# A change to a kernel

A Trainium2 kernel in raw Bass. Each change is traced through the code before it is run; then its result is given, and at the end why.

## The inputs

From the reference program:

~~~python
kernel_name = 'mk_flamingo_gated_d2_seqx_r4_c56b54'
~~~

The reference program's inputs, by name, type and shape:

~~~text
x: float32 [16, 112, 256]
ctx_768: float32 [16, 375, 192]
mask_BxS2_bk0: bool [16, 375]
g_xattn: float32 [2]
g_ffn: float32 [2]
L0_xattn_ln_x_g: float32 [192]
L0_xattn_ln_x_b: float32 [192]
L0_xattn_ln_l_g: float32 [256]
L0_xattn_ln_l_b: float32 [256]
L0_xattn_qn_g: float32 [64]
L0_xattn_kn_g: float32 [64]
L0_xattn_Wq: float32 [256, 256]
L0_xattn_Wkv: float32 [512, 192]
L0_xattn_Wlkv: float32 [512, 256]
L0_xattn_Wo: float32 [256, 256]
L0_xattn_bo: float32 [256]
L0_ffn_gate_query: float32 [16, 256]
L0_ffn_log_temp: float32 []
L0_ffn_w1: float32 [16, 256, 1024]
L0_ffn_b1: float32 [16, 1024]
L0_ffn_w2: float32 [16, 1024, 256]
L0_ffn_b2: float32 [16, 256]
L1_xattn_Wq: float32 [256, 256]
L1_xattn_bq: float32 [256]
L1_xattn_Wk: float32 [192, 256]
L1_xattn_bk: float32 [256]
L1_xattn_Wv: float32 [192, 256]
L1_xattn_bv: float32 [256]
L1_xattn_Wo: float32 [256, 256]
L1_xattn_bo: float32 [256]
L1_ffn_attn_norm_w: float32 [256]
L1_ffn_ffn_norm_w: float32 [256]
L1_ffn_wq: float32 [256, 256]
L1_ffn_wk: float32 [256, 256]
L1_ffn_wv: float32 [256, 256]
L1_ffn_wo: float32 [256, 256]
L1_ffn_router_w: float32 [256, 8]
L1_ffn_w1: float32 [8, 256, 512]
L1_ffn_w3: float32 [8, 256, 512]
L1_ffn_w2: float32 [8, 512, 256]
L1_ffn_freqs_cis: float32 [512, 16]
~~~

## The kernel

This version passes the check below. Parts that the changes do not touch are left out, as marked.

~~~python
from contextlib import ExitStack
import concourse.bass as bass
from concourse import mybir
F32 = mybir.dt.float32
F16 = mybir.dt.float16
U8 = mybir.dt.uint8
ALU = mybir.AluOpType
ACT = mybir.ActivationFunctionType
AX = mybir.AxisListType
B, S, D = 16, 112, 256
C, CD = 375, 192
CT, CP = 3, 125
CF = CD // 2
DC = D // 128
# ... lines 15 to 17 left out
PAD = 32
HG = 128 // PAD
E0, F0, CAP = 16, 1024, 64
SINKHORN = 6
E1, F1, TOP = 8, 512, 2
# ... lines 23 to 27 left out
COLS, ROWS = {}, {}
# ... lines 29 to 38 left out
    shape = list(ap.shape)
    shape[axis] = n
    return ap.broadcast_to(shape)
class Chain:
    def __init__(self, eng, sem, base=0):
        self.eng, self.sem, self.base, self.n = eng, sem, base, 0
# ... lines 45 to 48 left out
class Core:
    def __init__(self, nc, inputs, out):
        self.nc, self.inp, self.out = nc, inputs, out
        self.stack, self.ctx_stack = ExitStack(), ExitStack()
# ... lines 53 to 57 left out
    def col(self, name, c=0, n=1, parts=128):
        at = COLS[name][0] + c
        return self.cols[0:parts, at:at + n]
    def row(self, name, c=0, n=None, parts=S):
        at, width = ROWS[name]
        return self.rows[0:parts, at + c:at + c + (width - c if n is None else n)]
class Stage:
    def __init__(self, core, name):
        self.core, self.nc, self.name, self.stack = core, core.nc, name, ExitStack()
# ... lines 67 to 71 left out
    def sb(self, name, shape, dt=F32):
        return self.stack.enter_context(self.nc.sbuf_tensor(f"{self.name}_{name}", shape, dt))
    def bank(self, name, dt=F32, cols=512):
        return self.stack.enter_context(self.nc.psum_tensor(f"{self.name}_{name}", [128, cols], dt))
    def sem(self, name):
        self.core.spent.append(self.nc.alloc_semaphore(name=f"{self.name}_{name}"))
        return self.core.spent[-1]
    def block(self):
        return self.stack.enter_context(self.nc.Block())
def load_stage(core):
    nc, inp = core.nc, core.inp
    def keep(name, shape, dt=F32):
# ... lines 84 to 131 stand in the diff
                step(dve.scalar_tensor_tensor(out=dev[:], in0=dev[:], scalar=0.25, in1=dev[:],
                                              op0=ALU.mult, op1=ALU.mult))
                step(dve.tensor_tensor(tmp[:], raw[:, :, 2], raw[:, :, 5], ALU.add))
                step(dve.scalar_tensor_tensor(out=dev[:], in0=tmp[:], scalar=1.0 / n, in1=dev[:],
                                              op0=ALU.mult, op1=ALU.add))
                dve.tensor_scalar(var_eps, dev[:], LN_EPS, None, ALU.add).then_inc(var_ready, 1)
            @block.gpsimd
            def _(pool):
                pool.wait_ge(var_ready, 1)
                pool.tensor_tensor(rstd, var_eps, core.half[0:parts, 0:tiles], ALU.pow)
# ... lines 142 to 170 left out
def l0_xattn_stage(core):
    nc, inp = core.nc, core.inp
# ... lines 173 to 180 stand in the diff
        masks = st.sb("masks", [S, B, C], U8)
        maskadd = st.sb("maskadd", [S, 2, KEYS0])
        bo = st.sb("bo", [S, D])
        gq = st.sb("gq", [128, 1])
        cn = st.sb("cn", [CP, CT, CD])
# ... lines 186 to 208 left out
        (weights_in, dve_step, ready_once, mask_ready, cn_ready, trans_written, cT_ready, xT_ready, proj_written,
         kv_ready, sq_ready, ss_ready, rr_ready, kqn_ready, kT_written, kT_ready, qT_ready, score_written,
         scores_ready, probs_ready, pT_written, pT_ready, out_written, heads_ready, headsT_written,
         headsT_ready, wo_written, x_updated, held) = (st.sem(n) for n in
            "weights_in dve_step ready_once mask_ready cn_ready trans_written cT_ready xT_ready proj_written "
# ... lines 214 to 228 stand in the diff
                dve.wait_ge(weights_in, 64)
                step(dve.tensor_scalar(xve[:], xve[:], -LN_EPS, None, ALU.add))
                step(dve.tensor_tensor(xve[:], xve[:], xrstd[:], ALU.mult))
                step(dve.tensor_tensor(xve[:], xve[:], xrstd[:], ALU.mult))
                dve.tensor_scalar(xve[:], xve[:], LN_EPS, None, ALU.add).then_inc(ready_once, 1)
                dve.tensor_scalar(gq[:], core.col("qn_g"), HD0 ** -0.5, None, ALU.mult).then_inc(ready_once, 1)
# ... lines 235 to 240 left out
                def one_round(b, k, on):
                    n, m = b + 1, 1 - k
                    for part, what, j in XA0_ORDER:
# ... lines 244 to 310 left out
                        if what == "wo":
                            dve.wait_ge(wo_written, b)
                            dve.scalar_tensor_tensor(out=add[:], in0=outb[0:S, 0:D], scalar=core.gate[0:S, 0:1],
                                                     in1=bo[:], op0=ALU.mult, op1=ALU.add).then_inc(x_updated, 1)
# ... lines 315 to 320 stand in the diff
                pool.wait_ge(ready_once, 1)
                pool.tensor_tensor(xve[:], xve[:], core.half[0:S, 0:B], ALU.pow).then_inc(ready_once, 1)
                with pool.Fori(0, B) as b:
                    pool.wait_ge(ss_ready, 4 * b + 2)
                    pool.tensor_tensor(rrc[:], ssc[:], core.half[0:CP, 0:CT * H0], ALU.pow).then_inc(rr_ready, 1)
                    pool.wait_ge(ss_ready, 4 * b + 4)
                    pool.tensor_tensor(rrl[:], ssl[:], core.half[0:S, 0:2 * H0], ALU.pow).then_inc(rr_ready, 1)
# ... lines 328 to 375 left out
            def _(pe):
# ... lines 377 to 379 left out
                def one_round(b, k, on):
                    n, m = b + 1, 1 - k
                    for part, what, j in XA0_ORDER:
# ... lines 383 to 462 left out
                        if what == "wo":
                            pe.wait_ge(headsT_ready, b)
                            for c in range(DC):
                                last = pe.matmul(outb[0:S, 0:D], headsT[:, c, :], wo[:, c, :], start=(c == 0),
# ... lines 467 to 472 stand in the diff
    HALF = BE // 2
    core.norm_hi = keep("norm_hi", [S, B, D], F16)
# ... lines 475 to 483 stand in the diff
        invt = st.sb("invt", [S, 1])
        t = st.sb("t", [S, BE])
# ... lines 486 to 500 left out
        by_token2 = st.bank("by_token2")
        (loaded, dve_step, normed, split, xT_written, xT_ready, logits_written, t_ready, row_ready, row_written,
# ... lines 503 to 513 stand in the diff
                    for k in range(2):
                        xb = core.x[:, bass.ds(2 * i + k, 1), :].rearrange("p a c -> p (a c)")
                        hi = core.norm_hi[:, bass.ds(2 * i + k, 1), :].rearrange("p a c -> p (a c)")
                        lo = core.norm_lo[:, bass.ds(2 * i + k, 1), :].rearrange("p a c -> p (a c)")
                        dve.wait_ge(xT_written, 2 * i + k + 1)
                        dve.tensor_scalar(xn[:, k, :], xb, mean[:, bass.ds(2 * i + k, 1)],
                                          rstd[:, bass.ds(2 * i + k, 1)], ALU.subtract, ALU.mult).then_inc(normed, 1)
# ... lines 521 to 576 left out
            def _(act):
                act.activation(invt[:], core.row("log_temp"), ACT.Exp, scale=-1.0).then_inc(tscale, 1)
                with act.Fori(0, B // 2) as i:
                    for k in range(2):
                        act.wait_ge(xT_written, 2 * i + k + 3)
                        act.activation(xT[:, k, :], xTb[k][:, 0:DC * S], ACT.Copy).then_inc(xT_ready, 1)
                with act.Fori(0, SINKHORN) as i:
                    act.wait_ge(t_ready, 2 * i + 2)
                    act.activation(e[:], t[:], ACT.Exp).then_inc(e_ready, 1)
                    act.wait_ge(s_ready, 2 * i + 1)
                    act.activation(ln[:], s[:], ACT.Ln).then_inc(l_ready, 1)
                    act.wait_ge(row_ready, 3 * i + 2)
                    act.activation(v[:], u[:], ACT.Exp).then_inc(e_ready, 1)
                    act.wait_ge(s_ready, 2 * i + 2)
                    act.activation(ul[:], us[:], ACT.Ln).then_inc(l_ready, 1)
                act.wait_ge(row_ready, 3 * SINKHORN)
                act.activation(aff[:], u[:], ACT.Exp).then_inc(aff_ready, 1)
# ... lines 594 to 632 left out
def experts0_stage(core, keep):
    nc, inp = core.nc, core.inp
    FC = F0 // 128
    SLOTS = B * CAP
    NH = SLOTS // 512
    SEQH = B // NH
# ... lines 639 to 648 stand in the diff
        iota = st.sb("iota16", [S, CAP])
        pickT = st.sb("pickT", [128, NT * S], F16)
        identh = st.sb("identh", [S, S], F16)
        xT = st.sb("xT", [128, 2, DC, SLOTS], F16)
        h = st.sb("h", [128, 2, 512])
        hh = st.sb("hh", [128, 2, FC, SLOTS], F16)
        yf = st.sb("yf", [128, 2, D])
        y = st.sb("y", [128, 2, 2, D], F16)
        gat = [st.bank("gat0"), st.bank("gat1")]
        hid = [st.bank("hid0"), st.bank("hid1")]
# ... lines 659 to 698 stand in the diff
                dve.tensor_copy(iota[:], core.row("iota")).then_inc(const, 1)
                dve.wait_ge(const, 2)
                dve.sem_inc(x_updated, B + 2)
                dve.sem_inc(lo_ready, 2)
                dve.sem_inc(yf_ready, 2)
                dve.sem_inc(ylo_ready, 2)
                def choose(e):
                    at = core.place[:].rearrange("p (b e) -> p b e", e=E0)[:, :, bass.ds(e, 1)]
# ... lines 707 to 713 left out
                def one_expert(e, k, another):
                    for j in range(NJ):
                        f, n = j % FC, j // FC
                        at = slice(n * 512, (n + 1) * 512)
# ... lines 718 to 725 left out
                    for t in range(NT + 1):
# ... lines 727 to 731 left out
                        if t >= 1:
                            for q in range(2):
                                b = 2 * (t - 1) + q
                                dve.wait_ge(sc_written, B * e + b + 4)
                                dve.scalar_tensor_tensor(
                                    out=core.x[:, b, :], in0=sc[q][0:S, 0:D],
                                    scalar=core.gates[:, bass.ds(b * E0 + e, 1)], in1=core.x[:, b, :],
                                    op0=ALU.mult, op1=ALU.add).then_inc(x_updated, 1)
                        if t < NT:
                            dve.wait_ge(yhi_ready, NT * e + t + 1)
                            dve.tensor_tensor(y[:, t % 2, 1, :], yf[:, t % 2, :], y[:, t % 2, 0, :], ALU.subtract)\
# ... lines 743 to 748 stand in the diff
                each_expert(dve, E0, one_expert)
            @block.scalar
            def _(act):
                act.sem_inc(h_ready, 2)
                def gathered(e, g):
                    act.wait_ge(gat_written, G * e + g + 1)
# ... lines 755 to 761 stand in the diff
                        act.wait_ge(hid_written, NJ * e + j + 1)
                        act.wait_ge(lo_ready, NJ * e + j + 1)
                        act.activation(h[:, j % 2, :], hid[j % 2][:], ACT.Gelu_apprx_tanh, bias=b1[:, k, f:f + 1])\
                            .then_inc(h_ready, 1)
                        act.wait_ge(h_ready, NJ * e + j + 3)
                        act.activation(hh[:, 0, f, at], h[:, j % 2, :], ACT.Copy).then_inc(hi_ready, 1)
                    for t in range(NT):
                        act.wait_ge(yf_ready, NT * e + t + 3)
                        act.wait_ge(sc_written, B * e + 2 * t + 1)
                        act.activation(y[:, t % 2, 0, :], yf[:, t % 2, :], ACT.Copy).then_inc(yhi_ready, 1)
                        if another and t < G and t % 2 == 0:
                            gathered(e + 1, t)
                for g in range(0, G, 2):
                    gathered(0, g)
                each_expert(act, E0, one_expert)
            @block.tensor
            def _(pe):
# ... lines 779 to 781 left out
                def gather(e, g):
                    src = (core.norm_hi, core.norm_lo)[g // (DC * NH)]
                    c, n = g // NH % DC, g % NH
                    if g == 0:
                        pe.wait_ge(pick_ready, e + 1)
                    if g >= 2:
                        pe.wait_ge((xT0_ready, xT1_ready)[g % 2], G // 2 * e + g // 2)
                    for b in range(SEQH):
                        last = pe.matmul(gat[g % 2][:, b * CAP:(b + 1) * CAP],
                                         src[:, n * SEQH + b, c * 128:(c + 1) * 128],
# ... lines 792 to 798 stand in the diff
                        if j == FC:
                            pe.wait_ge(xT1_ready, G // 2 * (e + 1))
# ... lines 801 to 859 left out
def l1_xattn_stage(core, keep):
    nc, inp = core.nc, core.inp
    NC = H1 // HG
    VW = HD1 + 1
# ... lines 864 to 870 stand in the diff
        wo = st.sb("wo", [128, DC, D])
        bo, bq = st.sb("bo", [S, D]), st.sb("bq", [S, D])
        identh = st.sb("identh", [S, S], F16)
        cx = st.sb("cx", [CP, CT, CD])
# ... lines 875 to 897 left out
        maxb = [st.bank("max0"), st.bank("max1")]
# ... lines 899 to 920 stand in the diff
                      .then_inc(cx_in, 16)
            @block.gpsimd
            def _(pool):
                def lows(b):
                    for h in range(H1):
                        pool.wait_ge(ph_ready, H1 * b + h + 1)
                        after(pool, pv_written, H1 * b + h + 1 - NP)
                        pool.tensor_tensor(pl[:, h % NP, :], pT[:, h % NP, :], ph[:, h % NP, :], ALU.subtract)\
                            .then_inc(pl_ready, 1)
                lows(0)
                with pool.Fori(1, B) as b:
                    lows(b)
            @block.vector
            def _(dve):
                dve.tensor_scalar(bo[:], core.row("bo1"), core.gate[0:S, 1:2], None, ALU.mult).then_inc(const, 1)
                dve.tensor_scalar(bq[:], core.row("bq1"), HD1 ** -0.5, None, ALU.mult).then_inc(const, 1)
                dve.tensor_copy(identh[:], core.ident[0:S, 0:S]).then_inc(const, 1)
                dve.memset(q2[:], 0.0).then_inc(const, 1)
# ... lines 939 to 945 stand in the diff
                def normalise(b, half):
# ... lines 947 to 958 left out
                def one_round(b, k, heads_on, front_on, tail_on):
                    n, m = b + 1, 1 - k
                    on = {"H": heads_on, "F": front_on, "T": tail_on}
                    for part, what, j in XA1_ORDER:
# ... lines 963 to 970 left out
                        if what == "wo":
                            xb = core.x[:, bass.ds(b - 1, 1), :].rearrange("p a c -> p (a c)")
                            dve.wait_ge(wo_written, b)
                            dve.scalar_tensor_tensor(out=add[:], in0=mix[0:S, 0:D], scalar=core.gate[0:S, 1:2],
# ... lines 975 to 980 stand in the diff
                            dve.tensor_scalar(xn[:], xb, mean[:, bass.ds(n, 1)], rstd[:, bass.ds(n, 1)],
                                              ALU.subtract, ALU.mult).then_inc(normed, 1)
                            for c in range(2):
                                dve.wait_ge(cT_ready, 2 * n + c + 1)
                                dve.tensor_tensor(cT[:, c, 1, :], front[c][0:CF, 0:C], cT[:, c, 0, :], ALU.subtract)\
                                   .then_inc(cTl_ready, 1)
# ... lines 987 to 1023 left out
            def _(act):
                act.wait_ge(const, 6)
                def one_round(b, k, heads_on, front_on, tail_on):
                    n, m = b + 1, 1 - k
                    on = {"H": heads_on, "F": front_on, "T": tail_on}
                    for part, what, j in XA1_ORDER:
# ... lines 1030 to 1054 left out
                        if what == "q2T":
                            at, par = (b, k) if j else (n, m)
# ... lines 1057 to 1064 left out
                        if what == "v":
# ... lines 1066 to 1068 left out
                            act.wait_ge(v_step, 2 * (CT * n + j) + 1)
# ... lines 1070 to 1072 left out
                rounds(act, one_round, 0, B)
            @block.tensor
# ... lines 1075 to 1081 stand in the diff
                    n, m = b + 1, 1 - k
                    on = {"H": heads_on, "F": front_on, "T": tail_on}
                    for part, what, j in XA1_ORDER:
                        if not on[part]:
                            continue
                        if what == "st":
# ... lines 1088 to 1090 left out
                            for t in range(CT):
                                o, at = stb[j % 2][0:CP, t * S:(t + 1) * S], slice(t * CP, (t + 1) * CP)
# ... lines 1093 to 1097 left out
                        if what == "pv":
# ... lines 1099 to 1106 left out
                            at = [slice(t * S, (t + 1) * S) for t in range(CT)]
# ... lines 1108 to 1194 left out
                        if what == "max":
# ... lines 1196 to 1199 left out
                            for h in (2 * j, 2 * j + 1):
                                r = PAD * (h % HG)
                                after(pe, top_ready, H1 * n + h - 1)
# ... lines 1203 to 1208 stand in the diff
    ("H", "pv", 1), ("H", "pt", 2), ("F", "qkT", 1), ("T", "router", 0), ("H", "pv", 2), ("H", "pt", 3),
    ("H", "pv", 3), ("H", "out", 0),
]
def l1_self_attn_stage(core, keep):
    nc, inp = core.nc, core.inp
    NC = H1 // HG
# ... lines 1215 to 1223 stand in the diff
        router = st.sb("router", [128, DC, E1])
        freqs = st.sb("freqs", [S, HD1])
        cosr, sinr = st.sb("cosr", [S, HD1]), st.sb("sinr", [S, HD1])
        causal = st.sb("causal", [S, S])
# ... lines 1228 to 1248 left out
        (loaded, ready_once, n_ready, xr_ready, xT_written, xT_ready, qk_written, qk_step, qk_ready, v_written,
         v_ready, qkT_written, qkT_ready, score_written, sm_ready, top_ready, probs_ready, pT_written, pT_ready,
         out_written, heads_ready, headsT_written, headsT_ready, wo_written, h_ready, hss_ready, hrr_ready, hn_ready,
         hnT_written, hTf_ready, hTh_ready, router_written, dve_step, hT_kept, held) = (st.sem(n) for n in
            "loaded ready_once n_ready xr_ready xT_written xT_ready qk_written qk_step qk_ready v_written "
# ... lines 1254 to 1267 stand in the diff
                dve.wait_ge(loaded, 96)
                pair = lambda a: a[:].rearrange("p (k two) -> p k two", two=2)
                cos, sin = pair(freqs)[:, :, 0:1], pair(freqs)[:, :, 1:2]
                step(dve.tensor_copy(pair(cosr), cos.broadcast_to([S, HD1 // 2, 2])))
# ... lines 1272 to 1279 left out
                def one_round(b, k, heads_on, front_on, tail_on):
                    n = b + 1
                    on = {"H": heads_on, "F": front_on, "T": tail_on}
                    for part, what, j in SA_ORDER:
                        if not on[part]:
                            continue
                        if what == "norm":
                            xb = core.x[:, bass.ds(n, 1), :].rearrange("p a c -> p (a c)")
# ... lines 1288 to 1349 left out
                        if what == "router":
# ... lines 1351 to 1354 left out
                            dve.tensor_tensor(lo, hTf[:], hi, ALU.subtract).then_inc(hT_kept, 1)
                            dve.wait_ge(router_written, b)
                            dve.tensor_scalar(core.logits[:, bass.ds(b - 1, 1), :].rearrange("p a e -> p (a e)"),
                                              pm[0:S, 0:E1], 1.0, None, ALU.mult).then_inc(hT_kept, 1)
                rounds(dve, one_round, 0, B)
            @block.gpsimd
# ... lines 1361 to 1366 stand in the diff
            @block.scalar
            def _(act):
# ... lines 1369 to 1487 left out
def experts1_stage(core, keep):
    nc, inp = core.nc, core.inp
    FC = F1 // 128
    SEQ = 4
    NB = B // SEQ
    W = SEQ * S
    NJ = FC * NB
    with Stage(core, "ex1") as st:
# ... lines 1496 to 1539 stand in the diff
                dve.sem_inc(p_ready, 2)
                dve.sem_inc(pl_ready, 2)
                step = Chain(dve, dve_step)
                step(dve.tensor_reduce(mx[:], core.logits[:], AX.X, ALU.max))
                dve.tensor_tensor(l2[:], core.logits[:], widen(mx[:], 2, E1), ALU.subtract).then_inc(diff_ready, 1)
# ... lines 1545 to 1591 left out
            def _(act):
                act.sem_inc(g_ready, 2)
                act.wait_ge(diff_ready, 1)
                act.activation(combine[:], l2[:], ACT.Exp).then_inc(exp_ready, 1)
                with act.Fori(0, E1 // 2) as i:
                    for k in range(2):
                        e = 2 * i + k
                        def silu(j):
                            act.wait_ge(u_written, NJ * e + j + 1)
                            act.wait_ge(p_ready, NJ * e + j + 1)
                            act.activation(g[:, j % 2, :], ub[j % 2][:, 0:W], ACT.Silu).then_inc(g_ready, 1)
                        silu(0)
                        for j in range(NJ):
                            if j + 1 < NJ:
                                silu(j + 1)
                            f, n = j % FC, j // FC
                            act.wait_ge(p_ready, NJ * e + j + 3)
                            act.activation(ph[:, 0, f, n * W:(n + 1) * W], p[:, j % 2, :], ACT.Copy)\
                               .then_inc(ph_ready, 1)
            @block.tensor
            def _(pe):
                three = ((0, 0), (0, 1), (1, 0))
# ... lines 1614 to 1620 stand in the diff
                            for m, banks, ready, written in ((0, ub, g_ready, u_written), (1, zb, p_ready, z_written)):
                                pe.wait_ge(ready, NJ * e + j + 1)
                                for q, (c, a, z) in enumerate(terms):
                                    last = pe.matmul(banks[j % 2][:, 0:W],
                                                     w[m][:, k, a, c * F1 + f * 128:c * F1 + (f + 1) * 128],
# ... lines 1626 to 1637 left out
def build(nc, inputs, out):
    core = Core(nc, inputs, out)
    with core.stack:
# ... lines 1641 to 1643 left out
        for stages in ((routing_stage, experts0_stage), (l1_xattn_stage,), (l1_self_attn_stage, experts1_stage)):
            with ExitStack() as kept:
                def keep(name, shape, dt=F32):
                    return kept.enter_context(nc.sbuf_tensor(name, shape, dt))
# ... lines 1648 to 1654 left out
        def _(sp):
            sp.dma_start(core.out.rearrange("b s d -> s b d"), core.x[:]).then_inc(core.stored, 16)
            sp.wait_ge(core.stored, 16)
# ... lines 1658 to 1718 left out
~~~

## The check

Each version is built for the chip and then run in the instruction-level simulator with its race detector on. The run must end, and the outputs must be finite and agree with the reference within bounds. A version can fail by a data race, a semaphore race, a deadlock, NaN or inf, wrong values, a read of memory that it has not written, or a refusal by the build. The simulator fills memory that was never written with NaN and refuses most reads of bytes that still belong to an earlier tile.

## Change 1, to the kernel above

~~~diff
--- before.py
+++ after.py
@@ -84,48 +84,64 @@
         return core.stack.enter_context(nc.sbuf_tensor(name, shape, dt))
     core.stored = core.stack.enter_context(nc.semaphore("stored"))
     core.x = keep("x_tokens", [S, B, D])
+    core.x_sums = keep("x_sums", [S, B, 6])
     core.ident = keep("ident", [128, 128])
     core.cols = keep("cols", [128, NCOLS])
     core.rows = keep("rows", [128, NROWS])
     core.half = keep("minus_half", [128, 64])
     core.gate = keep("gate_tanh", [128, 4])
     core.ctx = core.ctx_stack.enter_context(nc.sbuf_tensor("ctx_tokens", [CP, B * CT, CD], F32))
+    core.ctx_sums = core.ctx_stack.enter_context(nc.sbuf_tensor("ctx_sums", [CP, B * CT, 6], F32))
+    PARTS = 4
+    SEQ = B // PARTS
     with Stage(core, "load") as st:
-        loaded = st.sem("loaded")
+        loaded, x_in = st.sem("loaded"), st.sem("x_in")
+        ctx_in = [st.sem(f"ctx_in{n}") for n in range(PARTS)]
         with nc.Block() as block:
             @block.sync
             def _(sp):
-                sp.dma_start(core.x[:], inp["x"].rearrange("b s d -> s b d")).then_inc(loaded, 16)
+                sp.dma_start(core.x[:], inp["x"].rearrange("b s d -> s b d")).then_inc(x_in, 16)
+                for n in range(PARTS):
+                    sp.dma_start(core.ctx[:, n * SEQ * CT:(n + 1) * SEQ * CT, :].rearrange("p (b t) d -> p b t d", t=CT),
+                                 inp["ctx"][n * SEQ:(n + 1) * SEQ, :, :].rearrange("b (t p) d -> p b t d", p=CP))\
+                      .then_inc(ctx_in[n], 16)
                 sp.dma_start(core.ident[:], inp["ident"]).then_inc(loaded, 16)
                 sp.dma_start(core.cols[:], inp["cols"]).then_inc(loaded, 16)
                 sp.dma_start(core.rows[:], inp["rows"].broadcast_to([128, NROWS])).then_inc(loaded, 16)
-                sp.dma_start(core.ctx[:].rearrange("p (b t) d -> p b t d", t=CT),
-                             inp["ctx"].rearrange("b (t p) d -> p b t d", p=CP)).then_inc(loaded, 16)
-                sp.wait_ge(loaded, 80)
+                sp.wait_ge(loaded, 48)
             @block.gpsimd
             def _(pool):
                 pool.memset(core.half[:], -0.5)
             @block.scalar
             def _(act):
-                act.wait_ge(loaded, 80)
+                act.wait_ge(loaded, 48)
                 act.activation(core.gate[:], core.rows[:, 0:4], ACT.Tanh)
-def stats_stage(core, name, x, parts, tiles, mean, var_eps, rstd):
+            @block.vector
+            def _(dve):
+                dve.wait_ge(x_in, 16)
+                sums(dve, core.x_sums, core.x, 0, B)
+                for n in range(PARTS):
+                    dve.wait_ge(ctx_in[n], 16)
+                    sums(dve, core.ctx_sums, core.ctx, n * SEQ * CT, SEQ * CT)
+def sums(dve, out, x, first, tiles):
+    with dve.Fori(0, tiles // 4) as i:
+        for k in range(4):
+            t = bass.ds(i * 4 + (first + k), 1)
+            dve.bn_stats(out[:, t, :].rearrange("p a b -> p (a b)"), x[:, t, :].rearrange("p a b -> p (a b)"))
+def stats_stage(core, name, raw, n, parts, tiles, mean, var_eps, rstd, loads=None):
     nc = core.nc
-    n = x.shape[2]
     with Stage(core, name) as st:
-        raw = st.sb("raw", [parts, tiles, 6])
         tmp = st.sb("tmp", [parts, tiles])
         dev = st.sb("dev", [parts, tiles])
         dve_step, var_ready = st.sem("dve_step"), st.sem("var_ready")
         with nc.Block() as block:
+            if loads is not None:
+                @block.sync
+                def _(sp):
+                    loads(sp)
             @block.vector
             def _(dve):
                 step = Chain(dve, dve_step)
-                with dve.Fori(0, tiles) as t:
-                    dve.bn_stats(raw[:, bass.ds(t, 1), :].rearrange("p a b -> p (a b)"),
-                                 x[:, bass.ds(t, 1), :].rearrange("p a b -> p (a b)")).then_inc(dve_step, 1)
-                dve.wait_ge(dve_step, tiles)
-                step.n = tiles
                 step(dve.tensor_tensor(mean, raw[:, :, 1], raw[:, :, 4], ALU.add))
                 step(dve.tensor_scalar(mean, mean, 0.5, None, ALU.mult))
                 step(dve.tensor_tensor(dev[:], raw[:, :, 1], raw[:, :, 4], ALU.subtract))
@@ -173,8 +189,6 @@
     with Stage(core, "xa0") as st:
         xmean, xve, xrstd = (st.sb(n, [S, B]) for n in ("xmean", "xve", "xrstd"))
         cmean, cve, crstd = (st.sb(n, [CP, B * CT]) for n in ("cmean", "cve", "crstd"))
-        stats_stage(core, "xa0_xs", core.x, S, B, xmean[:], xve[:], xrstd[:])
-        stats_stage(core, "xa0_cs", core.ctx, CP, B * CT, cmean[:], cve[:], crstd[:])
         wkv = st.sb("wkv", [CF, 2, 2 * D])
         wl = st.sb("wl", [128, DC, 3 * D])
         wo = st.sb("wo", [128, DC, D])
@@ -214,15 +228,15 @@
             "kv_ready sq_ready ss_ready rr_ready kqn_ready kT_written kT_ready qT_ready score_written "
             "scores_ready probs_ready pT_written pT_ready out_written heads_ready headsT_written "
             "headsT_ready wo_written x_updated held".split())
+        def loads(sp):
+            sp.dma_start(wkv[:], inp["w0kv"].rearrange("(c p) n -> p c n", p=CF)).then_inc(weights_in, 16)
+            sp.dma_start(wl[:], inp["w0l"].rearrange("(c p) n -> p c n", p=128)).then_inc(weights_in, 16)
+            sp.dma_start(wo[:], inp["w0o"].rearrange("(c p) n -> p c n", p=128)).then_inc(weights_in, 16)
+            sp.dma_start(masks[:].rearrange("p b c -> p (b c)"),
+                         inp["mask"].broadcast_to([S, B * C])).then_inc(weights_in, 16)
+        stats_stage(core, "xa0_xs", core.x_sums, D, S, B, xmean[:], xve[:], xrstd[:], loads)
+        stats_stage(core, "xa0_cs", core.ctx_sums, CD, CP, B * CT, cmean[:], cve[:], crstd[:])
         with nc.Block() as block:
-            @block.sync
-            def _(sp):
-                sp.dma_start(wkv[:], inp["w0kv"].rearrange("(c p) n -> p c n", p=CF)).then_inc(weights_in, 16)
-                sp.dma_start(wl[:], inp["w0l"].rearrange("(c p) n -> p c n", p=128)).then_inc(weights_in, 16)
-                sp.dma_start(wo[:], inp["w0o"].rearrange("(c p) n -> p c n", p=128)).then_inc(weights_in, 16)
-                sp.dma_start(masks[:].rearrange("p b c -> p (b c)"),
-                             inp["mask"].broadcast_to([S, B * C])).then_inc(weights_in, 16)
-                sp.wait_ge(weights_in, 64)
             @block.vector
             def _(dve):
                 step = Chain(dve, dve_step)
@@ -315,6 +329,8 @@
                             dve.wait_ge(x_updated, 2 * b - 1)
                             xb = core.x[:, bass.ds(b - 1, 1), :].rearrange("p a c -> p (a c)")
                             dve.tensor_tensor(xb, xb, add[:], ALU.add).then_inc(x_updated, 1)
+                            dve.wait_ge(x_updated, 2 * b)
+                            dve.bn_stats(core.x_sums[:, bass.ds(b - 1, 1), :].rearrange("p a b -> p (a b)"), xb)
                 xa0_rounds(dve, one_round)
             @block.gpsimd
             def _(pool):
@@ -467,6 +483,16 @@
                                                  stop=(c == DC - 1))
                             last.then_inc(wo_written, 1)
                 xa0_rounds(pe, one_round)
+def split_weights(core, pool, e, k):
+    n = 4 * e
+    pool.wait_ge(core.w_in, 32 * e + 32)
+    w1r, w2r = (w[:].rearrange("p c f -> p (c f)") for w in (core.w1f, core.w2f))
+    pool.sem_inc(core.w_held, 1)
+    pool.tensor_copy(core.w1[:, k, 0, :], w1r).then_inc(core.w_split, 1)
+    pool.tensor_copy(core.w2[:, k, 0, :], w2r).then_inc(core.w_split, 1)
+    pool.wait_ge(core.w_split, n + 2)
+    pool.tensor_tensor(core.w1[:, k, 1, :], w1r, core.w1[:, k, 0, :], ALU.subtract).then_inc(core.w_split, 1)
+    pool.tensor_tensor(core.w2[:, k, 1, :], w2r, core.w2[:, k, 0, :], ALU.subtract).then_inc(core.w_split, 1)
 def routing_stage(core, keep):
     nc, inp = core.nc, core.inp
     BE = B * E0
@@ -475,9 +501,12 @@
     core.norm_lo = keep("norm_lo", [S, B, D], F16)
     core.place = keep("place", [S, BE])
     core.gates = keep("gates", [S, BE])
+    FC = F0 // 128
+    core.w1f, core.w2f = keep("w1f", [128, DC, F0]), keep("w2f", [128, FC, D])
+    core.w1 = keep("w1", [128, 2, 2, DC * F0], F16)
+    core.w2 = keep("w2", [128, 2, 2, FC * D], F16)
     with Stage(core, "route") as st:
         mean, ve, rstd = (st.sb(n, [S, B]) for n in ("mean", "ve", "rstd"))
-        stats_stage(core, "route_s", core.x, S, B, mean[:], ve[:], rstd[:])
         gq = st.sb("gq", [128, DC, E0])
         xn = st.sb("xn", [S, 2, D])
         xT = st.sb("xT", [128, 2, DC * S])
@@ -503,11 +532,16 @@
          m_ready, e_ready, s_ready, l_ready, token_written, aff_ready, place_written, tscale) = (
             st.sem(n) for n in "loaded dve_step normed split xT_written xT_ready logits_written t_ready row_ready "
             "row_written m_ready e_ready s_ready l_ready token_written aff_ready place_written tscale".split())
+        core.w_in, core.w_split, core.w_held = st.sem("w_in"), st.sem("w_split"), st.sem("w_held")
+        def loads(sp):
+            sp.dma_start(gq[:], inp["gate_query"].rearrange("(c p) n -> p c n", p=128)).then_inc(loaded, 16)
+            sp.dma_start(core.w1f[:], inp["w1"][0, :, :].rearrange("(c p) f -> p c f", p=128)).then_inc(core.w_in, 16)
+            sp.dma_start(core.w2f[:], inp["w2"][0, :, :].rearrange("(c p) f -> p c f", p=128)).then_inc(core.w_in, 16)
+        stats_stage(core, "route_s", core.x_sums, D, S, B, mean[:], ve[:], rstd[:], loads)
         with nc.Block() as block:
-            @block.sync
-            def _(sp):
-                sp.dma_start(gq[:], inp["gate_query"].rearrange("(c p) n -> p c n", p=128)).then_inc(loaded, 16)
-                sp.wait_ge(loaded, 16)
+            @block.gpsimd
+            def _(pool):
+                split_weights(core, pool, 0, 0)
             @block.vector
             def _(dve):
                 with dve.Fori(0, B // 2) as i:
@@ -639,10 +673,7 @@
     NT = SLOTS // 128
     G = 2 * DC * NH
     with Stage(core, "ex0") as st:
-        w1f = st.sb("w1f", [128, DC, F0])
-        w2f = st.sb("w2f", [128, FC, D])
-        w1 = st.sb("w1", [128, 2, 2, DC * F0], F16)
-        w2 = st.sb("w2", [128, 2, 2, FC * D], F16)
+        w1f, w2f, w1, w2, w_in, w_split = core.w1f, core.w2f, core.w1, core.w2, core.w_in, core.w_split
         b1 = st.sb("b1", [128, 2, FC])
         b2 = st.sb("b2", [128, 2, D])
         pick = st.sb("pick", [S, B, CAP], F16)
@@ -659,40 +690,42 @@
         yb = [st.bank("y0"), st.bank("y1")]
         sc = [st.bank("sc0"), st.bank("sc1")]
         pTb = sc[0][:].bitcast(F16)
-        (w_in, w_split, pick_ready, gat_written, xT0_ready, xT1_ready, picks_written, pickT_ready, hid_written,
+        (b_in, pick_ready, gat_written, xT0_ready, xT1_ready, picks_written, pickT_ready, hid_written,
          h_ready, hi_ready, lo_ready, y_written, yf_ready, yhi_ready, ylo_ready, sc_written, x_updated, const,
          held) = (st.sem(n) for n in
-            "w_in w_split pick_ready gat_written xT0_ready xT1_ready picks_written pickT_ready hid_written "
+            "b_in pick_ready gat_written xT0_ready xT1_ready picks_written pickT_ready hid_written "
             "h_ready hi_ready lo_ready y_written yf_ready yhi_ready ylo_ready sc_written x_updated const held".split())
         NJ = FC * NH
         with nc.Block() as block:
             @block.sync
             def _(sp):
-                with sp.Fori(0, E0 // 2) as i:
-                    for k in range(2):
-                        e = bass.ds(2 * i + k, 1)
-                        sp.wait_ge(w_split, 4 * (2 * i + k) + 4)
-                        sp.dma_start(w1f[:], inp["w1"][e, :, :].rearrange("a (c p) f -> p (a c) f", p=128))\
-                          .then_inc(w_in, 16)
-                        sp.dma_start(w2f[:], inp["w2"][e, :, :].rearrange("a (c p) f -> p (a c) f", p=128))\
-                          .then_inc(w_in, 16)
-                        sp.wait_ge(x_updated, B * (2 * i + k) + 2)
-                        sp.dma_start(b1[:, k, :], inp["b1"][e, :, :].rearrange("a p c -> p (a c)")).then_inc(w_in, 16)
-                        sp.dma_start(b2[:, k, :], inp["b2"][e, :].broadcast_to([128, D])).then_inc(w_in, 16)
+                def biases(e, k):
+                    at = bass.ds(e, 1)
+                    sp.wait_ge(x_updated, B * e + 2)
+                    sp.dma_start(b1[:, k, :], inp["b1"][at, :, :].rearrange("a p c -> p (a c)")).then_inc(b_in, 16)
+                    sp.dma_start(b2[:, k, :], inp["b2"][at, :].broadcast_to([128, D])).then_inc(b_in, 16)
+                def weights(e):
+                    at = bass.ds(e, 1)
+                    sp.wait_ge(w_split, 4 * e)
+                    sp.dma_start(w1f[:], inp["w1"][at, :, :].rearrange("a (c p) f -> p (a c) f", p=128))\
+                      .then_inc(w_in, 16)
+                    sp.dma_start(w2f[:], inp["w2"][at, :, :].rearrange("a (c p) f -> p (a c) f", p=128))\
+                      .then_inc(w_in, 16)
+                biases(0, 0)
+                with sp.Fori(0, E0 // 2 - 1) as i:
+                    for e, k in ((2 * i + 1, 1), (2 * i + 2, 0)):
+                        weights(e)
+                        biases(e, k)
+                weights(E0 - 1)
+                biases(E0 - 1, 1)
             @block.gpsimd
             def _(pool):
-                pool.sem_inc(w_split, 4)
-                with pool.Fori(0, E0 // 2) as i:
-                    for k in range(2):
-                        n = 4 * (2 * i + k) + 4
-                        pool.wait_ge(w_in, 64 * (2 * i + k) + 64)
-                        w1r, w2r = (w[:].rearrange("p c f -> p (c f)") for w in (w1f, w2f))
-                        pool.sem_inc(held, 1)
-                        pool.tensor_copy(w1[:, k, 0, :], w1r).then_inc(w_split, 1)
-                        pool.tensor_copy(w2[:, k, 0, :], w2r).then_inc(w_split, 1)
-                        pool.wait_ge(w_split, n + 2)
-                        pool.tensor_tensor(w1[:, k, 1, :], w1r, w1[:, k, 0, :], ALU.subtract).then_inc(w_split, 1)
-                        pool.tensor_tensor(w2[:, k, 1, :], w2r, w2[:, k, 0, :], ALU.subtract).then_inc(w_split, 1)
+                with pool.Fori(0, E0 // 2 - 1) as i:
+                    for e, k in ((2 * i + 1, 1), (2 * i + 2, 0)):
+                        pool.wait_ge(x_updated, B * e + 2)
+                        split_weights(core, pool, e, k)
+                pool.wait_ge(x_updated, B * (E0 - 1) + 2)
+                split_weights(core, pool, E0 - 1, 1)
             @block.vector
             def _(dve):
                 dve.tensor_copy(identh[:], core.ident[0:S, 0:S]).then_inc(const, 1)
@@ -743,6 +776,10 @@
                                .then_inc(ylo_ready, 1)
                         if another and t < G and t % 2 == 1:
                             gathered(e + 1, t)
+                        if not another and t >= 1:
+                            dve.wait_ge(x_updated, B * e + B + 2 + 2 * t)
+                            for b in (2 * t - 2, 2 * t - 1):
+                                dve.bn_stats(core.x_sums[:, b, :], core.x[:, b, :])
                 choose(0)
                 for g in range(1, G, 2):
                     gathered(0, g)
@@ -755,7 +792,7 @@
                     act.activation(xT[:, g // (DC * NH), g // NH % DC, g % NH * 512:(g % NH + 1) * 512],
                                    gat[0][:], ACT.Copy).then_inc(xT0_ready, 1)
                 def one_expert(e, k, another):
-                    act.wait_ge(w_in, 64 * e + 64)
+                    act.wait_ge(b_in, 32 * e + 32)
                     for j in range(NJ):
                         f, n = j % FC, j // FC
                         at = slice(n * 512, (n + 1) * 512)
@@ -792,7 +829,7 @@
                                          pick[:, n * SEQH + b, :], start=True, stop=True)
                     last.then_inc(gat_written, 1)
                 def one_expert(e, k, another):
-                    pe.wait_ge(w_split, 4 * e + 8)
+                    pe.wait_ge(w_split, 4 * e + 4)
                     pe.wait_ge(xT0_ready, G // 2 * (e + 1))
                     for j in range(NJ):
                         f, n = j % FC, j // FC
@@ -864,7 +901,6 @@
     NP = 4
     with Stage(core, "xa1") as st:
         mean, ve, rstd = (st.sb(n, [S, B]) for n in ("mean", "ve", "rstd"))
-        stats_stage(core, "xa1_s", core.x, S, B, mean[:], ve[:], rstd[:])
         wq = st.sb("wq", [128, DC, D])
         wf = st.sb("wf", [CF, 2, H1 * PAD + D])
         wh, wl = (st.sb(n, [CF, 2, H1 * PAD + D], F16) for n in ("wh", "wl"))
@@ -899,22 +935,24 @@
         front = [st.bank("front0"), st.bank("front1")]
         outb, mix = st.bank("outb"), st.bank("mix")
         mixh = mix[:].bitcast(F16)
-        (loaded, cx_in, const, w_ready, normed, cT_written, cT_ready, cTl_ready, xT_written, xT_ready, q_written, q_step, q_ready,
+        (loaded, wf_in, cx_in, const, w_ready, normed, cT_written, cT_ready, cTl_ready, xT_written, xT_ready, q_written, q_step, q_ready,
          q1T_written, q1T_ready, k_written, khi_ready, klow_ready, k1_ready, k2_ready, v_written, v_ready,
          max_written, top_ready, m_ready, q2T_written, q2T_ready, st_written, probs_ready, ph_ready, pl_ready, pv_written,
          norm_step, heads_ready, v_step, headsT_written, headsT_ready, wo_written, x_updated) = (st.sem(n) for n in
-            "loaded cx_in const w_ready normed cT_written cT_ready cTl_ready xT_written xT_ready q_written q_step q_ready "
+            "loaded wf_in cx_in const w_ready normed cT_written cT_ready cTl_ready xT_written xT_ready q_written q_step q_ready "
             "q1T_written q1T_ready k_written khi_ready klow_ready k1_ready k2_ready v_written v_ready "
             "max_written top_ready m_ready q2T_written q2T_ready st_written probs_ready ph_ready pl_ready pv_written norm_step heads_ready v_step "
             "headsT_written headsT_ready wo_written x_updated".split())
         second, first, place = (core.col("pad_masks", n) for n in range(3))
+        def loads(sp):
+            sp.dma_start(wf[:], inp["w1kv"].rearrange("(c p) n -> p c n", p=CF)).then_inc(wf_in, 16)
+            sp.dma_start(cx[:], inp["ctx"][0, :, :].rearrange("(t p) d -> p t d", p=CP)).then_inc(cx_in, 16)
+            sp.dma_start(wq[:], inp["w1q"].rearrange("(c p) n -> p c n", p=128)).then_inc(loaded, 16)
+            sp.dma_start(wo[:], inp["w1o"].rearrange("(c p) n -> p c n", p=128)).then_inc(loaded, 16)
+        stats_stage(core, "xa1_s", core.x_sums, D, S, B, mean[:], ve[:], rstd[:], loads)
         with nc.Block() as block:
             @block.sync
             def _(sp):
-                sp.dma_start(wq[:], inp["w1q"].rearrange("(c p) n -> p c n", p=128)).then_inc(loaded, 16)
-                sp.dma_start(wf[:], inp["w1kv"].rearrange("(c p) n -> p c n", p=CF)).then_inc(loaded, 16)
-                sp.dma_start(wo[:], inp["w1o"].rearrange("(c p) n -> p c n", p=128)).then_inc(loaded, 16)
-                sp.dma_start(cx[:], inp["ctx"][0, :, :].rearrange("(t p) d -> p t d", p=CP)).then_inc(cx_in, 16)
                 with sp.Fori(1, B) as b:
                     sp.wait_ge(cT_written, 2 * b)
                     sp.dma_start(cx[:], inp["ctx"][bass.ds(b, 1), :, :].rearrange("a (t p) d -> p (a t) d", p=CP))\
@@ -939,7 +977,7 @@
                 dve.memset(v[:], 0.0).then_inc(const, 1)
                 dve.wait_ge(const, 5)
                 dve.memset(v[:, :, :, :, HD1:VW], 1.0).then_inc(const, 1)
-                dve.wait_ge(loaded, 48)
+                dve.wait_ge(wf_in, 16)
                 dve.tensor_copy(wh[:], wf[:]).then_inc(w_ready, 1)
                 dve.wait_ge(w_ready, 1)
                 dve.tensor_tensor(wl[:], wf[:], wh[:], ALU.subtract).then_inc(w_ready, 1)
@@ -975,6 +1013,8 @@
                                                      in1=bo[:], op0=ALU.mult, op1=ALU.add).then_inc(x_updated, 1)
                             dve.wait_ge(x_updated, 2 * b - 1)
                             dve.tensor_tensor(xb, xb, add[:], ALU.add).then_inc(x_updated, 1)
+                            dve.wait_ge(x_updated, 2 * b)
+                            dve.bn_stats(core.x_sums[:, bass.ds(b - 1, 1), :].rearrange("p a b -> p (a b)"), xb)
                         if what == "ctx":
                             xb = core.x[:, bass.ds(n, 1), :].rearrange("p a c -> p (a c)")
                             after(dve, xT_written, n)
@@ -1075,7 +1115,7 @@
             def _(pe):
                 idc, ids = core.ident[0:CP, 0:CP], core.ident[0:S, 0:S]
                 terms = [(c, w, z) for c in range(2) for w, z in ((wh, 0), (wh, 1), (wl, 0))]
-                pe.wait_ge(loaded, 48)
+                pe.wait_ge(loaded, 32)
                 pe.wait_ge(const, 6)
                 pe.wait_ge(w_ready, 2)
                 def one_round(b, k, heads_on, front_on, tail_on):
@@ -1203,6 +1243,20 @@
                                 pe.matmul(maxb[h % 2][0:S, 0:C], q1T[r:r + PAD, m, c, :], k1[r:r + PAD, m, c, :],
                                           start=True, stop=True, tile_position=(r, 0)).then_inc(max_written, 1)
                 rounds(pe, one_round, 0, B)
+def load_mixture(core, sp, e):
+    for dst, name in zip(core.mf, ("m_w1", "m_w3", "m_w2")):
+        sp.dma_start(dst[:].rearrange("p (c f) -> p c f", f=F1 if name != "m_w2" else D),
+                     core.inp[name][bass.ds(e, 1), :, :].rearrange("a (c p) f -> p (a c) f", p=128))\
+          .then_inc(core.m_in, 16)
+def split_mixture(core, pool, e, k):
+    pool.wait_ge(core.m_in, 48 * e + 48)
+    pool.sem_inc(core.m_held, 1)
+    for n in range(3):
+        pool.tensor_copy(core.mw[n][:, k, 0, :], core.mf[n][:]).then_inc(core.m_split, 1)
+    pool.wait_ge(core.m_split, 6 * e + 3)
+    for n in range(3):
+        pool.tensor_tensor(core.mw[n][:, k, 1, :], core.mf[n][:], core.mw[n][:, k, 0, :], ALU.subtract)\
+            .then_inc(core.m_split, 1)
 SA_ORDER = [
     ("F", "norm", 0), ("H", "sc", 0), ("H", "sc", 1), ("T", "hT", 0), ("F", "x", 0), ("H", "sc", 2), ("T", "wo", 0), ("H", "pt", 0),
     ("F", "v", 0), ("F", "qk", 0), ("H", "sc", 3), ("H", "pv", 0), ("H", "pt", 1), ("T", "hn", 0), ("F", "qkT", 0),
@@ -1215,9 +1269,10 @@
     core.base = keep("base", [S, B, D])
     core.hT = keep("hT", [128, 2, DC, B * S], F16)
     core.logits = keep("logits", [S, B, E1])
+    core.mf = [keep(n, [128, 2 * F1]) for n in ("m_w1f", "m_w3f", "m_w2f")]
+    core.mw = [keep(n, [128, 2, 2, 2 * F1], F16) for n in ("m_w1", "m_w3", "m_w2")]
     with Stage(core, "sa") as st:
         mean, ve, rstd, ms, rms = (st.sb(n, [S, B]) for n in ("mean", "ve", "rstd", "ms", "rms"))
-        stats_stage(core, "sa_s", core.x, S, B, mean[:], ve[:], rstd[:])
         wqk = st.sb("wqk", [128, DC, 2 * D])
         wv = st.sb("wv", [128, DC, D])
         wo = st.sb("wo", [128, DC, D])
@@ -1254,14 +1309,15 @@
             "v_ready qkT_written qkT_ready score_written sm_ready top_ready probs_ready pT_written pT_ready "
             "out_written heads_ready headsT_written headsT_ready wo_written h_ready hss_ready hrr_ready hn_ready "
             "hnT_written hTf_ready hTh_ready router_written dve_step hT_kept held".split())
+        core.m_in, core.m_split, core.m_held = st.sem("m_in"), st.sem("m_split"), st.sem("m_held")
+        def loads(sp):
+            for dst, src in ((wqk, "s_wqk"), (wv, "s_wv"), (wo, "s_wo"), (router, "router")):
+                sp.dma_start(dst[:], inp[src].rearrange("(c p) n -> p c n", p=128)).then_inc(loaded, 16)
+            sp.dma_start(freqs[:], inp["freqs"][0:S, :]).then_inc(loaded, 16)
+            sp.dma_start(causal[:], inp["causal"]).then_inc(loaded, 16)
+            load_mixture(core, sp, 0)
+        stats_stage(core, "sa_s", core.x_sums, D, S, B, mean[:], ve[:], rstd[:], loads)
         with nc.Block() as block:
-            @block.sync
-            def _(sp):
-                for dst, src in ((wqk, "s_wqk"), (wv, "s_wv"), (wo, "s_wo"), (router, "router")):
-                    sp.dma_start(dst[:], inp[src].rearrange("(c p) n -> p c n", p=128)).then_inc(loaded, 16)
-                sp.dma_start(freqs[:], inp["freqs"][0:S, :]).then_inc(loaded, 16)
-                sp.dma_start(causal[:], inp["causal"]).then_inc(loaded, 16)
-                sp.wait_ge(loaded, 96)
             @block.vector
             def _(dve):
                 step = Chain(dve, dve_step)
@@ -1361,6 +1417,7 @@
             def _(pool):
                 pool.wait_ge(ready_once, 1)
                 pool.tensor_tensor(rms[:], ms[:], core.half[0:S, 0:B], ALU.pow).then_inc(ready_once, 1)
+                split_mixture(core, pool, 0, 0)
                 with pool.Fori(0, B) as b:
                     pool.wait_ge(hss_ready, 2 * b + 2)
                     pool.tensor_tensor(hrr[:], hss[:], core.half[0:S, 0:1], ALU.pow).then_inc(hrr_ready, 1)
@@ -1496,44 +1553,31 @@
         combine = st.sb("combine", [S, B, E1])
         l2, eq, run, sel = (st.sb(n, [S, B, E1]) for n in ("l2", "eq", "run", "sel"))
         mx, tot = st.sb("mx", [S, B]), st.sb("tot", [S, B])
-        wf = [st.sb("w1f", [128, DC * F1]), st.sb("w3f", [128, DC * F1]), st.sb("w2f", [128, FC * D])]
-        w = [st.sb(n, [128, 2, 2, 1024], F16) for n in ("w1", "w3", "w2")]
+        w, w_split = core.mw, core.m_split
         g = st.sb("g", [128, 2, W])
         p = st.sb("p", [128, 2, W])
         ph = st.sb("ph", [128, 2, FC, B * S], F16)
         ub = [st.bank("u0"), st.bank("u1")]
         zb = [st.bank("z0"), st.bank("z1")]
         yb = [st.bank(f"y{n}") for n in range(4)]
-        (w_in, w_split, u_written, z_written, g_ready, p_ready, ph_ready, pl_ready, y_written, x_updated, dve_step,
+        (u_written, z_written, g_ready, p_ready, ph_ready, pl_ready, y_written, x_updated, dve_step,
          exp_ready, diff_ready, held) = (st.sem(n) for n in
-            "w_in w_split u_written z_written g_ready p_ready ph_ready pl_ready y_written x_updated dve_step "
+            "u_written z_written g_ready p_ready ph_ready pl_ready y_written x_updated dve_step "
             "exp_ready diff_ready held".split())
         with nc.Block() as block:
             @block.sync
             def _(sp):
-                with sp.Fori(0, E1 // 2) as i:
-                    for k in range(2):
-                        e = 2 * i + k
-                        sp.wait_ge(w_split, 6 * e + 6)
-                        sp.wait_ge(x_updated, B * e + 4)
-                        for dst, name in zip(wf, ("m_w1", "m_w3", "m_w2")):
-                            sp.dma_start(dst[:].rearrange("p (c f) -> p c f", f=F1 if name != "m_w2" else D),
-                                         inp[name][bass.ds(e, 1), :, :].rearrange("a (c p) f -> p (a c) f", p=128))\
-                              .then_inc(w_in, 16)
+                with sp.Fori(1, E1) as e:
+                    sp.wait_ge(w_split, 6 * e)
+                    load_mixture(core, sp, e)
             @block.gpsimd
             def _(pool):
-                pool.sem_inc(w_split, 6)
-                with pool.Fori(0, E1 // 2) as i:
-                    for k in range(2):
-                        e = 2 * i + k
-                        pool.wait_ge(w_in, 48 * e + 48)
-                        pool.sem_inc(held, 1)
-                        for n in range(3):
-                            pool.tensor_copy(w[n][:, k, 0, :], wf[n][:]).then_inc(w_split, 1)
-                        pool.wait_ge(w_split, 6 * e + 9)
-                        for n in range(3):
-                            pool.tensor_tensor(w[n][:, k, 1, :], wf[n][:], w[n][:, k, 0, :], ALU.subtract)\
-                                .then_inc(w_split, 1)
+                with pool.Fori(0, E1 // 2 - 1) as i:
+                    for e, k in ((2 * i + 1, 1), (2 * i + 2, 0)):
+                        pool.wait_ge(x_updated, B * e + 4)
+                        split_mixture(core, pool, e, k)
+                pool.wait_ge(x_updated, B * (E1 - 1) + 4)
+                split_mixture(core, pool, E1 - 1, 1)
             @block.vector
             def _(dve):
                 dve.sem_inc(x_updated, B + 4)
@@ -1614,7 +1658,7 @@
                 with pe.Fori(0, E1 // 2) as i:
                     for k in range(2):
                         e = 2 * i + k
-                        pe.wait_ge(w_split, 6 * e + 12)
+                        pe.wait_ge(w_split, 6 * e + 6)
                         for j in range(NJ):
                             f, n = j % FC, j // FC
                             terms = [(c, a, z) for c in range(DC) for a, z in three]
~~~

### Trace

1. The hunks, in order.
 - load: adds `x_sums` [S,B,6] and `ctx_sums`, semaphores `x_in` and `ctx_in[0..3]`, `loaded` 80→48, and DVE `sums`.
 - stats_stage: takes `raw` sums and an optional `loads(sp)`; the bn_stats loop is gone.
 - xa0: four weight DMAs move to the stats block; the sp wait on 64 is gone; bn_stats is added after each x update.
 - route: keeps `w1f,w2f,w1,w2`, with `w_in,w_split,w_held`; expert 0 is loaded and split there.
 - ex0: reuses those buffers; new `b_in`; sp, pool, act and pe waits are renumbered; bn_stats is added for the last expert.
 - xa1: `wf_in` is separated, `loaded` 48→32, DMAs are hoisted, bn_stats is added.
 - sa/ex1: `mf`, `mw`, `m_in`, `m_split`, `m_held`; mixture expert 0 is prefetched in sa.

2. Load. Does every bn_stats read landed data? x: `dve.wait_ge(x_in, 16)`, one DMA on that semaphore. ctx part n has 4·3 = 12 tiles, its own `ctx_in[n]`, and 12//4 = 3 trips covering 12n..12n+11; the last part ends at 47. x has 4 trips, 0..15. `loaded` carries three DMAs and is waited at their total, 48. All nineteen tensor rows exist before their readers.

3. stats_stage. `Chain` starts at 0 with no earlier increments, and the removed `step.n = tiles` belonged to the removed loop. `n` is D or CD as an argument, replacing `x.shape[2]`. `raw` was written in an earlier Block. The variance formula is unchanged.

4. xa0. The removed sp wait was `weights_in` 64. DVE still has `dve.wait_ge(weights_in, 64)`, the total of four DMAs. The first lines of the PE body are left out, so its own weight wait cannot be seen. The bn_stats for sequence b-1: the update chain takes x_updated from 2b-2 to 2b, and `dve.wait_ge(x_updated, 2 * b)` precedes the read. At b=1 that is 2, at b=16 it is 32. The same-engine hazard is covered.

5. Space. The kept expert weights are 8192+8192+16384+16384 = 49152 bytes, formerly in ex0; they add to route, where ctx (36864) is to be gone. sa gains 12288+24576 = 36864. Printed tiles leave ample margin. Tensor names such as "w1" match input keys, as do the existing `keep("ident", ...)` and `keep("cols", ...)`, which build.

6. Expert 0 weights. Two DMAs give `w_in` 32; `split_weights(core, pool, 0, 0)` waits 32, copies two, waits w_split 2, subtracts two, leaving 4. PE waits `4 * e + 4` = 4. Expert 1: sp waits w_split 4, then loads; pool waits w_in 64. Can w_in 64 be met by expert 2's loads? Those need w_split 8, which pool produces only after w_in 64. Last: e=15 waits w_split 60, w_in 512. Each batch is ordered after the previous wait.

7. Reuse of slot k in `w1`, `w2`. Pool now waits `x_updated` at 16e+2. The counter starts at 18, so e=2 needs 34, meaning 16 updates, expert 0 complete; e=1 needs 18, already there, and slot 1 is fresh. e=15 needs 242 = 18+14·16, expert 13 complete. That replaces the ordering formerly carried through the bias DMAs.

8. Biases. sp runs `biases(0, 0)`: `sp.wait_ge(x_updated, 2)`, then two DMAs, +16 each on `b_in`. Next `weights(1)`: `sp.wait_ge(w_split, 4)`, already met by the route split. Then `biases(1, 1)`: `sp.wait_ge(x_updated, 18)`. DVE does `dve.sem_inc(x_updated, B + 2)`, a single +18, which meets both 2 and 18. So sp issues two more DMAs on `b_in` with nothing having shown that the first two landed. Act for expert 0 waits `b_in` 32.

9. Could something order the second pair after act's wait? Candidates are w_split 4 (produced in route, before any bias DMA) and x_updated 18 (DVE's opening increment, which depends only on `const`). Neither comes after `act.wait_ge(b_in, 32 * e + 32)`. sp itself never waits on `b_in`. Four increments of 16 can be outstanding, and the value 32 can be made of expert 0's `b1` plus expert 1's `b1`, while expert 0's `b2` is in flight, or of parts of all four. The Trainium skill's page "DMA: Bandwidth & Descriptors" says completion is not FIFO per issuing engine, and that with two DMAs in flight on one semaphore the wait can pass before the earlier one has landed. Issue order on sp therefore does not help.

10. How did the old code close this? It waited w_split ≥ 4e+4 before the next loads; for expert 1 that is 8, reached only after pool had passed w_in 64, which counted both biases. That link was removed with `b_in`.

11. Middle trip: biases(2) needs x_updated 34, expert 0 finished; act has then passed b_in 32 only. biases(1) are not shown landed, since act's wait of 64 for expert 1 may be pending. The same overlap repeats for every later expert, so it is structural.

12. Last expert in ex0: bn_stats waits `B * e + B + 2 + 2 * t`; with e=15, t=8 that is 274 = 18+256, all updates done. Each t covers b = 2t-2 and 2t-1, so all 16 sums are rewritten.

13. xa1: `wf_in` 16 is one DMA; `loaded` has two, and PE waits 32. The first `cx_in` DMA precedes the b=1 one, which waits `cT_written` 2, after cx has been used. bn_stats follows x_updated 2b.

14. sa/ex1: `m_in` 48 is three DMAs; e=1's loads need m_split 6, produced after pool passed 48. Pool waits 16e+4 with a start of 20: e=2 needs 36, expert 0 complete. PE waits 6e+6. `m_in` keeps the one-batch-at-a-time link that `b_in` lacks.

15. Weighing. Weights, statistics and mixture counts balance, with some weight waits in unprinted lines. The deciding fault is act's `b_in` wait at expert 0: expert 1's bias increments can meet it on any schedule, because their issue depends only on an opening `sem_inc` and an old split. It may also let act read `b1` early, but the ambiguous semaphore comes first. The forecast is a semaphore race in the experts0 stage.

Verdict before the run: it fails with a semaphore race (chance of passing: 8 in 100).

### Result

The version failed with a semaphore race.

~~~text
SemaphoreRace: Activation (I-12742) waits for semaphore $163 ex0_b_in >= 32, which can be met by SP (I-2515) (incremented it to 16), SP (I-2516) (incremented it to 32) and also by SP (I-2544) (incremented it to 48), SP (I-2549) (incremented it to 64): on hardware the wait may pass after either.
~~~

## Trying a fix

Steps 8 to 10 found this: Activation's `act.wait_ge(b_in, 32 * e + 32)` is I-12742, SP I-2515 and I-2516 are expert 0's bias DMAs, I-2544 and I-2549 expert 1's. SP must observe `b_in` at `32 * e` before issuing pair e; `w_in` and `m_in` already have such links.

~~~diff
--- before.py
+++ after.py
@@ -712,4 +712,5 @@
                     sp.dma_start(w2f[:], inp["w2"][at, :, :].rearrange("a (c p) f -> p (a c) f", p=128))\
                       .then_inc(w_in, 16)
+                    sp.wait_ge(b_in, 32 * e)
                 biases(0, 0)
                 with sp.Fori(0, E0 // 2 - 1) as i:
~~~

Before pair e, SP waits for exactly the 2e increments of 16 from earlier pairs, so later increments follow those that Activation counts. The call for expert 1 waits 32 and the last waits 480. No deadlock is added, because these DMAs were issued earlier and depend on nothing later. No memory or semaphore is added. The remaining risk is another fault hidden behind this one, such as a stale weight wait in an unprinted line. Chance of passing: 87 in 100.

The patched version passed the check.

The pass confirms that the patched lines remove this race and that nothing hidden behind it fails the check; it was not run on a chip. The patch cures the fault, and gives up having two bias pairs in flight. "SP must observe `b_in` at `32 * e`" is too strong: a semaphore per slot `k` would also do. The forecast's "stale weight wait in an unprinted line" was a guess, and the run showed none.

## Why change 1 failed

By the Trainium skill's DMA page, completion is not FIFO per issuing engine, and a shared semaphore can reach a count before the earlier DMA has landed. The old kernel's next loads waited for `w_split` 8, which followed Pool's `w_in` 64, biases included. By the skill page a chip could be harmed too: `bias=b1[:, k, f:f + 1]` could be read before it lands. That was not run.

The trace in hindsight. The forecast before the run was right. Steps 8 and 9 decided it, step 10 correctly found the lost link, and step 11 that later experts overlap too.

Step 2 is false in "All nineteen tensor rows exist before their readers": the printed load stage keeps nine tensors (`x`, `x_sums`, `ident`, `cols`, `rows`, `half`, `gate`, `ctx`, `ctx_sums`).

The patched version settles the open doubts of step 4 (PE's unprinted weight wait) and step 5 (space and names) for the check, since it leaves those lines alone.

To carry over. When batches of DMAs share a semaphore, check that each batch's increments are ordered after the wait on the previous batch, or after the increments which that wait counts, with the opening `sem_inc` credits counted. Otherwise give the batches separate semaphores, for instance one per buffer slot, and hold each of these to the same rule.
